# A change to a kernel

A Trainium2 kernel in raw Bass. Each change is traced through the code before it is run; then its result is given, and at the end why.

## The inputs

From the reference program:

~~~python
kernel_name = 'mk_adaln_d1_jaxref_r8_2cc42c'
~~~

The reference program's inputs, by name, type and shape:

~~~text
L0_attn_x: float32 [4, 512, 128]
L0_attn_Wq: float32 [128, 128]
L0_attn_bq: float32 [128]
L0_attn_Wk: float32 [128, 128]
L0_attn_bk: float32 [128]
L0_attn_Wv: float32 [128, 128]
L0_attn_bv: float32 [128]
L0_attn_Wo: float32 [128, 128]
L0_attn_bo: float32 [128]
L0_ffn_Wm: float32 [128, 128]
L0_ffn_bm: float32 [128]
L0_ffn_expert_emb: float32 [16, 16]
L0_ffn_W1: float32 [16, 16, 64]
L0_ffn_b1: float32 [16, 64]
L0_ffn_W2: float32 [16, 64, 16]
L0_ffn_b2: float32 [16, 16]
L0_ffn_Wo: float32 [128, 128]
L0_ffn_bo: float32 [128]
L0_c: float32 [4, 128]
L0_wmod: float32 [128, 768]
~~~

## The kernel

This version passes the check below. Parts that the changes do not touch are left out, as marked.

~~~python
from contextlib import ExitStack
import numpy as np
import concourse.bass as bass
from concourse import mybir
ALU = mybir.AluOpType
ACT = mybir.ActivationFunctionType
AX = mybir.AxisListType
BF16 = mybir.dt.bfloat16
F32 = mybir.dt.float32
P = 128
NB, T, D = 4, 512, 128
TT = T // P
NH, HS = 16, 8
NR = HS // 2
NP = NH // 2
BLK = 64
NS = T // BLK
NG = 2
GP = NP // NG
VW = P // GP
FH, FD, NE, FI = 8, 16, 16, 64
# ... lines 22 to 29 left out
PARTS_R = (0, 1, 2, 0, 1, 0)
# ... lines 31 to 43 left out
LN_LINKS, ROPE_LINKS, SHIFT_LINKS, NORM_LINKS, SPLIT_LINKS, ROUTE_LINKS = 7, 4, 4, 2, 3, (0, 5, 10, 14)
# ... lines 45 to 59 left out
STEPS = [(2 * q + hp, half) for q in range(FH // 4) for half in range(2) for hp in range(2)]
EH = NEP // 2
UNITS = NG * NU + len(STEPS) * EH
RING = 8
CONSUMED = NG * NSS + 2 * len(STEPS)
GMS = 2 * FH
HALVES = 2 * len(STEPS)
MAXIMA = [[("max", g, u) for u in range(len(MAX_UNITS))] for g in range(NG)]
MAXIMA = MAXIMA[0] + MAXIMA[1][:6] + [("mT", 0)] + MAXIMA[1][6:] + [("mT", 1)]
CHUNKS = {}
for t in range(2, HALVES + 1):
    CHUNKS[t] = MAXIMA[(len(MAXIMA) - 1) * (t - 2) // (HALVES - 1):(len(MAXIMA) - 1) * (t - 1) // (HALVES - 1)]
CHUNKS[HALVES + 1] = MAXIMA[-1:]
CB0_AT = HALVES - 2
CB0_LATE, CB1_EARLY = HALVES - 1, HALVES - 1
# ... lines 75 to 77 left out
UNITS0 = [[("max", g, u) for u in range(len(MAX_UNITS))] for g in range(NG)]
# ... lines 79 to 81 left out
def slots():
    order = [("early", k) for k in range(2)]
    late = []
    for g in range(NG):
        for i in range(NSS):
            order += [(part, g, u) for u in range(NU) if SCORE_UNITS[u][0] == i and (g or u >= EARLY) for part in ("half", "scores")]
# ... lines 88 to 91 left out
def columns_of(slot):
    if slot[0] == "early":
        return EARLY * T
    if slot[0] in ("half", "scores"):
# ... lines 96 to 107 left out
def opening():
    def ahead(uses):
        return [("second", use) for use in uses]
    parts = [PREPARE + ["v"] + ahead(PREPARE), ALONE]
    parts += [[use if phase == "first" else (phase, use) for uses in WOVEN.values() for phase, use in uses]]
    parts[2] += ahead(["v", ("oT", 0), ("oT", 1)])
    parts += [ahead(LEFT[:-2]), ahead(LEFT[-2:])]
# ... lines 115 to 127 left out
for t in range(2, HALVES + 2):
    MIDDLE += ["cb0"] * (t == CB0_AT) + CHUNKS[t]
MIDDLE += ["cb1", "fo"]
MISC = {("first", 0): OPENING, ("loop", 0): MIDDLE, ("loop", 1): MIDDLE,
# ... lines 132 to 136 left out
for phase, uses in MISC.items():
# ... lines 138 to 140 left out
SOFT, EXPERT = NG * NU, len(STEPS) * EH
CONSUMER = {"softmax": [u // NU * NSS + SCORE_UNITS[u % NU][0] for u in range(SOFT)],
            "experts": [2 * (u // EH) + 1 for u in range(EXPERT)]}
GROUPS = {"softmax": NG * NSS, "experts": 2 * len(STEPS)}
assert SOFT % 2 == 0 and EXPERT % 2 == 0
def softmax_at(m, turn=None):
    if turn is None and m == 0:
        return 0, 0, None
    b = m - 1 if turn is None else turn
    return UNITS * b + SOFT, CONSUMED * b + GROUPS["softmax"], "experts"
def experts_at(b, last=False):
    if last:
        return UNITS * b + SOFT, CONSUMED * b + GROUPS["softmax"], "experts"
    return UNITS * b + 2 * SOFT, CONSUMED * b + 2 * GROUPS["softmax"], "softmax"
# ... lines 155 to 158 left out
K_BLOCKS = [(c, a, j) for c, j in enumerate(PARTS_R) for a in range(2)]
STACKED = {"k_dense": 16 * NC, "q_block0": 16 * len(Q_BLOCKS[0]), "q_block1": 16 * len(Q_BLOCKS[1]), "q_dense": 16 * NC, "k_block": 32 * NC}
FROM_SCALAR = 3
ENDS = [("", slice(0, T // 2), slice(0, TT // 2)), ("+", slice(T // 2, T), slice(TT // 2, TT))]
CREDIT = {
    "misc_read": 2, "ring_read": 2, "nm_ready": NG,
    "k_dense_stacked": STACKED["k_dense"], "q_block0_stacked": 0, "q_block1_stacked": STACKED["q_block1"], "q_dense_stacked": STACKED["q_dense"],
    "k_block_stacked": 0, "shift_stacked0": 96,
    "shift_stacked1": 96, "t_stacked": 16 * NC, "gm_ready0": GMS // 2, "gm_ready1": GMS // 2, "biased": GMS // 2, "stored": 16,
}
def build(nc, x, pack_a, pack_b, pack_c, w1_rows, shift_ones, out):
    with ExitStack() as ctx:
        def sb(name, shape, dt=F32):
            return ctx.enter_context(nc.sbuf_tensor(name, shape, dt))
        big = ctx.enter_context(nc.psum_tensor("big", [P, 4, T], F32))
# ... lines 174 to 183 left out
        xs = sb("xs", [P, NB, TT, D])
# ... lines 185 to 187 left out
        minus_half = sb("minus_half", [P, TT])
# ... lines 189 to 200 left out
        stats = sb("stats", [P, 2, TT, 6])
        mean = sb("mean", [P, 2, TT])
        var = sb("var", [P, 2, TT])
        rpow = sb("rpow", [P, 2, TT])
        rtmp = sb("rtmp", [P, 2, TT])
        rstd = sb("rstd", [P, 2, TT])
        xn = sb("xn", [P, TT, D])
# ... lines 208 to 217 left out
        mx = sb("mx", [P, NG, GP, NS])
        nm = sb("nm", [GP * NS, NG, 3, P], BF16)
        nmr = sb("nmr", [GP * NS, P])
        ring = sb("ring", [P, RING, 2 * T])
        osb = sb("osb", [P, T])
        rden = sb("rden", [P, NG, TT * GP, 2])
        y = sb("y", [P, TT, NG, GP, 2, HS])
        yT = sb("yT", [P, T])
        xb = sb("xb", [P, TT, D])
        x1 = sb("x1", [P, TT, D])
        x1b = sb("x1b", [P, TT, D])
# ... lines 229 to 232 left out
        lg = sb("lg", [P, TT * FH, NE])
        ex = sb("ex", [P, TT * FH, NE])
        first = sb("first", [P, TT * FH, NE])
        second = sb("second", [P, TT * FH, NE])
        top = sb("top", [P, TT * FH])
        tot = sb("tot", [P, TT * FH])
        rtot = sb("rtot", [P, TT * FH])
# ... lines 240 to 248 left out
        osum_of = [t.rearrange("p (t h) e -> p t (h e)", t=TT) for t in lg_of]
# ... lines 250 to 261 left out
        s = {n: ctx.enter_context(nc.semaphore(n)) for n in (
            "a_loaded", "b_loaded", "c_loaded", "x0_loaded", "x1_loaded", "x_loaded", "w1_loaded", "ones_loaded",
            "nought_ready", "zeroed", "cleared", "k_block_cleared", "spare_cleared", "mod_linked", "marks", "tabled", "shapes_ready", "exp_ready", "abs_ready", "sil_ready", "mod_ready",
            "gates_filled", "gates_folded", "setup_link", "modb_ready", "w1_ready", "summed", "rows_cleared", "tokens_one",
            "var_ready", "pow_ready", "xn_ready", "out_gates", "w1_rounded", "w1_less", "expert_gates", "xb_ready", "x1b_ready",
            "misc_filled", "misc_read", "ring_filled", "ring_read", "consumed", "acc_read",
# ... lines 268 to 274 stand in the diff
            if here[0] in HOSTS:
                host = HOSTS[here[0]]
                return MISC_START[host] + MISC[host].index((here[0], name))
            return MISC_START[here] + MISC[here].index(name)
# ... lines 279 to 284 left out
        def wait_bank_free(eng, here, name):
            if here[0] in ("first", "second"):
                before = OPENING_PREVIOUS[use_of(here, name)]
                if before is not None:
                    eng.wait_ge(s["misc_read"], before + 1 + CREDIT["misc_read"])
# ... lines 290 to 293 left out
        def wait_read(eng, here, name):
            eng.wait_ge(s["misc_read"], use_of(here, name) + 1 + CREDIT["misc_read"])
        def wait_stacked(eng, stack, b):
            name = f"{stack}_stacked"
            if isinstance(b, int) and b * STACKED[stack] + CREDIT[name] == 0:
                return
            eng.wait_ge(s[name], b * STACKED[stack] + CREDIT[name])
# ... lines 301 to 307 left out
        def wait_softmax_over(eng, m, turn=None):
            if turn is not None:
                wait_consumed(eng, softmax_at(None, turn), GROUPS["softmax"] - 1)
            elif m:
                wait_consumed(eng, softmax_at(m - 1), GROUPS["softmax"] - 1)
# ... lines 313 to 321 left out
        def shift_rows(eng, b, g, halves=range(2)):
            eng.wait_ge(s["nm_ready"], b * NG + g + 1 + CREDIT["nm_ready"])
            for a in halves:
                for j in range(3):
                    r = 3 * a + j
                    eng.dma_start(q_dense_of[b][r:r + 1, GP * g:GP * g + GP, :],
                                  nm[:, g, j, BLK * a:BLK * a + BLK]).then_inc(shift_stacked[g], 16)
# ... lines 329 to 341 left out
        def _(sp):
            xv = x.rearrange("b (t p) d -> p b t d", p=P)
            sp.dma_start(xs[:, 0], xv[:, 0]).then_inc(s["x0_loaded"], 16)
            sp.dma_start(cc[:, :], pack_c).then_inc(s["c_loaded"], 16)
            sp.dma_start(ca[:, :], pack_a).then_inc(s["a_loaded"], 16)
            sp.dma_start(xs[:, 1], xv[:, 1]).then_inc(s["x1_loaded"], 16)
            sp.dma_start(w1f, w1_rows).then_inc(s["w1_loaded"], 16)
            sp.dma_start(cb[:, :], pack_b).then_inc(s["b_loaded"], 16)
            for b in range(2, NB):
                sp.dma_start(xs[:, b], xv[:, b]).then_inc(s["x_loaded"], 16)
            for n in ("k_dense_stacked", "q_block1_stacked", "q_dense_stacked", "shift_stacked0", "shift_stacked1", "t_stacked", "stored"):
                sp.sem_inc(s[n], CREDIT[n])
# ... lines 354 to 374 left out
            def stack_shift(b, groups=range(NG)):
# ... lines 376 to 384 left out
            def spread_weights(here, slots=range(GMS)):
                wait_read(sp, here, "wT")
                for n in slots:
                    h, half = weighted(n)
                    r = 32 * (h // 2) + 2 * (h % 2) + half
                    src = wT[r:r + 29:4, :].unsqueeze(1).to_broadcast([NE // 2, FD, T])
                    sp.dma_start(gm[:, n, :], src).then_inc(w_spread[n], 16)
            def store(here, unit="fo", tiles=slice(0, TT)):
# ... lines 393 to 412 left out
            for b in range(NB - 2):
                here = ("loop", b)
# ... lines 415 to 424 left out
            sp.wait_ge(s["tail_ones"], 1)
# ... lines 426 to 433 left out
            sp.wait_ge(s["stored"], 16 * (NB - 1 + len(ENDS)) + CREDIT["stored"])
        @block.gpsimd
        def _(pool):
# ... lines 437 to 445 left out
            def rsqrt(n, norm):
                pool.wait_ge(s["var_ready"], n + 1)
                pool.tensor_tensor(rpow[:, norm, :], var[:, norm, :], minus_half[:, :], ALU.pow).then_inc(s["pow_ready"], 1)
            rsqrt(0, 0)
# ... lines 450 to 462 left out
            def stack_q(b):
# ... lines 464 to 467 left out
                if b > 1:
                    pool.wait_ge(s["t_stacked"], 16 * NC * (b - 1) + CREDIT["t_stacked"])
# ... lines 470 to 477 left out
            def k_blocks(b, blocks):
                for c, a, j in blocks:
                    block_diagonal(pool, k_block_of[b], c, a, j, 64, "k_block")
            def cut_weights(k):
# ... lines 482 to 485 left out
                pool.tensor_tensor(rounded, w1p, less, ALU.mult).then_inc(s["w1_less"], 1)
# ... lines 487 to 491 left out
            def fold_gates(k):
                pool.wait_ge(s["abs_ready"], 2 * k + 2)
                pool.tensor_scalar(graw[k], graw[k], 0.0, 0.5, ALU.is_ge, ALU.subtract).then_inc(s["gates_folded"], 1)
                pool.tensor_scalar(gabs[k], gabs[k], 0.25, 2.0, ALU.max, ALU.mult).then_inc(s["gates_folded"], 1)
                pool.wait_ge(s["gates_folded"], 3 * k + 2)
                pool.tensor_tensor(gate[:, k, :, :], graw[k], gabs[k], ALU.mult).then_inc(s["gates_folded"], 1)
            def fold_out(b, here=None):
# ... lines 499 to 501 left out
                pool.tensor_tensor(wog[:, :], B["woT"], gate[:, 0, b, :], ALU.mult).then_inc(ready, 1)
                pool.tensor_tensor(bog[:, :], B["bout"], gate[:, 0, b, :], ALU.mult).then_inc(ready, 1)
                pool.wait_ge(ready, 2 * b + 2)
                pool.tensor_tensor(xb[:, :, :], xs[:, b, :, :],
                                   bog[:, :].unsqueeze(1).to_broadcast([P, TT, D]), ALU.add).then_inc(s["xb_ready"], 1)
            def fold_experts(here):
                b = here[1]
                pool.wait_ge(s["misc_read"], MISC_START[here] + CREDIT["misc_read"])
                ready = s["expert_gates"]
                pool.tensor_tensor(bofg[:, :], B["bof"], gate[:, 1, b, :], ALU.mult).then_inc(ready, 1)
                for k in range(2):
                    pool.tensor_tensor(wofg[:, k, :], wof[:, k, :], gate[:, 1, b, :], ALU.mult).then_inc(ready, 1)
            def add_bias(here):
# ... lines 515 to 517 left out
                pool.tensor_tensor(x1b[:, :, :], x1[:, :, :],
                                   bofg[:, :].unsqueeze(1).to_broadcast([P, TT, D]), ALU.add).then_inc(s["x1b_ready"], 1)
            def experts_out(b, blocks=(), between={}):
                blocks = list(blocks)
                for n in range(1, GMS, 2):
                    pool.wait_ge(w_spread[n], 16 * b + 32)
                    pool.wait_ge(s["gm_ready1"], b * (GMS // 2) + n // 2 + GMS // 2)
                    wait_taken(pool, b, n)
                    pool.tensor_tensor(gm[:, n, :], biased[n // 2 % 2], gm[:, n, :], ALU.mult).then_inc(s["gm_ready1"], 1)
                    k_blocks(b + 2, blocks[:2])
                    del blocks[:2]
                    if n in (7, 9):
# ... lines 530 to 535 stand in the diff
                    pool.tensor_tensor(gm[:, h, :], gm[:, h, :], gm[:, 4 + h, :], ALU.add).then_inc(s["summed"], 1)
                    pool.wait_ge(s["summed"], 4 * b + h + 1)
            pool.sem_inc(s["gm_ready1"], CREDIT["gm_ready1"])
            rsqrt(1, 0)
            stack_q(0)
            rsqrt(2, 0)
# ... lines 542 to 546 left out
            k_blocks(0, K_BLOCKS)
# ... lines 548 to 554 left out
            k_blocks(1, K_BLOCKS)
# ... lines 556 to 569 left out
            for b in range(NB - 2):
                here = ("loop", b)
                fold_experts(here)
                rsqrt(2 * b + 3, 1)
                wait_read(pool, here, "lg")
# ... lines 575 to 584 stand in the diff
            wait_read(pool, here, "lg")
            fold_out(NB - 1, here)
            add_bias(here)
            experts_out(NB - 2, between={5: lambda: rsqrt(2 * NB - 1, 1)})
# ... lines 589 to 593 left out
        def _(act):
            act.sem_inc(s["ring_read"], CREDIT["ring_read"])
            act.sem_inc(s["biased"], CREDIT["biased"])
# ... lines 597 to 601 left out
            act.activation(sil[:, 0, :], C["cT"], ACT.Exp, scale=-1.0).then_inc(s["exp_ready"], 1)
# ... lines 603 to 620 left out
            def transform(kind, phase, u, src, dst, func, scale):
                act.wait_ge(s["ring_filled"], phase[0] + u + 1)
                wait_slot_free(act, kind, phase, u)
                act.activation(dst, src, func, scale=scale).then_inc(s["ring_read"], 1)
            def turn(b, parts=range(3)):
                if 0 in parts:
                    for stack in ("q_block0", "q_block1", "k_block"):
# ... lines 628 to 632 left out
            def softmax(phase, between):
                for u in range(SOFT):
                    if u in between:
                        between[u]()
                    src = big[:, 2 * (u % 2):2 * (u % 2) + 2, :]
                    dst = ring[:, (phase[0] + u) % RING, :].rearrange("p (k w) -> p k w", k=2)
                    transform("softmax", phase, u, src, dst, ACT.Exp, SCALE)
            def take_sums(phase, groups=range(NG)):
# ... lines 641 to 643 left out
            def values(here, b, turn=None):
                wait_softmax_over(act, b, turn)
                act.wait_ge(s["misc_read"], use_of(here, "v") + CREDIT["misc_read"])
                wait_filled(act, here, "v")
                src = bank(here, "v").rearrange("q (s p d) -> q p s d", s=NS, p=NP)
                for a in range(2):
                    h = slice(BLK * a, BLK * a + BLK)
                    ins = act.copy(vals[h, :, :, (HS + 1) * a:(HS + 1) * a + HS], src[h])
                ins.then_inc(s["misc_read"], 1)
            def route(here):
                wait_read(act, here, "lg")
                act.activation(ex[:, :, :], lg_of[here[1]], ACT.Exp).then_inc(s["ex_ready"], 1)
            def load_table(func):
                act.activation(tabled[:, 0:1], minus_half[:, 0:1], func).then_inc(s["tabled"], 1)
            def add_bias(b, phase, n):
                _, half = weighted(n)
                wait_consumed(act, phase, n)
# ... lines 661 to 667 stand in the diff
                    src = big[:, 2 * (u % 2):2 * (u % 2) + 2, :]
                    dst = ring[:, (phase[0] + u) % RING, :].rearrange("p (k w) -> p k w", k=2)
                    if b == NB - 1 and u == EXPERT - 1:
                        for k in range(2):
                            transform("experts", phase, u, src[:, k], dst[:, k], ACT.Gelu, 1.0)
                    else:
                        transform("experts", phase, u, src, dst, ACT.Gelu, 1.0)
# ... lines 675 to 680 stand in the diff
                act.wait_ge(s["tabled"], k)
                load_table(func)
            def tail_route():
                change_table(2 * NB - 2, ACT.Exp)
                route(("tail", NB - 1))
                change_table(2 * NB - 1, ACT.Gelu)
            act.wait_ge(s["shapes_ready"], 1)
            load_table(ACT.Exp)
# ... lines 689 to 698 left out
            softmax(softmax_at(0), {})
            take_sums(softmax_at(0))
            values(("second", 0), 1)
            for b in range(NB - 2):
                softmax(softmax_at(None, b), {
                    TURN_AT[0]: lambda: turn(b + 2, [0]), TURN_AT[1]: lambda: turn(b + 2, [1]),
# ... lines 705 to 712 stand in the diff
            experts(NB - 2, experts_at(NB - 2), {2: lambda: take_sums(softmax_at(NB - 1), [1]), TAIL_ROUTE_AT: tail_route})
            experts(NB - 1, experts_at(NB - 1, last=True))
        @block.vector
        def _(dve):
            for n in ("misc_read", "nm_ready", "gm_ready0"):
                dve.sem_inc(s[n], CREDIT[n])
# ... lines 719 to 726 left out
            def route_links(b, part):
                done = [ROUTE_LINKS[part]]
                def link(ins):
                    done[0] += 1
                    assert done[0] <= ROUTE_LINKS[part + 1]
                    ins.then_inc(s["route_link"], 1)
                    dve.wait_ge(s["route_link"], b * ROUTE_LINKS[-1] + done[0])
# ... lines 734 to 740 left out
            def silu():
# ... lines 742 to 744 left out
                dve.tensor_tensor(sil[:, 2, :], sil[:, 0, :], C["cT"], ALU.mult).then_inc(s["sil_ready"], 1)
# ... lines 746 to 751 left out
            def pick_modulation(b, norm):
                dve.tensor_copy(modb[:, norm, :], mod[:, :, b]).then_inc(s["modb_ready"], 1)
            def statistics(src, b, n, norm, link):
                if b or norm:
                    pick_modulation(b, norm)
# ... lines 757 to 762 stand in the diff
                link(dve.scalar_tensor_tensor(out=var[:, norm, :], in0=dev_e, scalar=EPS * D, in1=dev_o,
                                              op0=ALU.add, op1=ALU.add))
                dve.tensor_scalar(mean[:, norm, :], mean[:, norm, :], 0.5, None, ALU.mult)
                link(dve.scalar_tensor_tensor(out=rtmp[:, norm, :], in0=rtmp[:, norm, :], scalar=0.25, in1=rtmp[:, norm, :],
                                              op0=ALU.mult, op1=ALU.mult))
# ... lines 768 to 773 stand in the diff
                link(dve.scalar_tensor_tensor(out=rtmp[:, norm, :], in0=rtmp[:, norm, :], scalar=-0.5, in1=var[:, norm, :],
# ... lines 775 to 784 stand in the diff
                wait_filled(dve, here, unit)
                dve.tensor_scalar(dst[:, :], bank(here, unit), scale, shift, ALU.mult, ALU.add).then_inc(s["misc_read"], 1)
            def cut(src, parts, link, done, halves=(0, 1)):
                if 0 in halves:
                    link(dve.tensor_copy(parts[0][:, :], src))
                    link(dve.tensor_tensor(rest[:, :], src, parts[0][:, :], ALU.subtract))
                if 1 in halves:
                    link(dve.tensor_copy(parts[1][:, :], rest[:, :]))
                    dve.tensor_tensor(parts[2][:, :], rest[:, :], parts[1][:, :], ALU.subtract).then_inc(s[done], 1)
            def rotate(here, b):
                link = links("rope_link", ROPE_LINKS, b)
                wait_filled(dve, here, "ue")
                dve.scalar_tensor_tensor(out=rot[:, :], in0=bank(here, "ue"), scalar=A["be"], in1=A["cos"],
                                         op0=ALU.add, op1=ALU.mult).then_inc(s["misc_read"], 1)
                wait_filled(dve, here, "uo")
                dve.scalar_tensor_tensor(out=rest[:, :], in0=bank(here, "uo"), scalar=A["bd"], in1=A["sin"],
                                         op0=ALU.add, op1=ALU.mult).then_inc(s["misc_read"], 1)
                wait_read(dve, here, "uo")
                link(dve.tensor_tensor(rot[:, :], rot[:, :], rest[:, :], ALU.subtract))
            def cut_rotated(b, half=None):
                if half != 1:
                    for stack in ("k_dense", "q_dense"):
# ... lines 807 to 811 left out
            def values(here):
                wait_filled(dve, here, "v")
                src = bank(here, "v").rearrange("q (s p d) -> q p s d", s=NS, p=NP)
                for a in range(2):
                    h = slice(BLK * a, BLK * a + BLK)
                    ins = dve.tensor_copy(vals[h, :, :, (HS + 1) * a:(HS + 1) * a + HS], src[h])
                ins.then_inc(s["misc_read"], 1)
            def maximum(here, g, u):
# ... lines 820 to 823 left out
                src = bank(here, unit)[:, 0:n * w].rearrange("p (n w) -> p n w", w=w)
                dve.tensor_reduce(mx[:, g, k:k + n, blk], src, AX.X, ALU.max).then_inc(s["misc_read"], 1)
# ... lines 826 to 829 left out
                    else:
                        shift(here, b, use[1])
            def shift(here, b, g):
                link = links("shift_link", SHIFT_LINKS, b, g, NG)
# ... lines 834 to 844 stand in the diff
                link = links("norm_link", NORM_LINKS, m, g, NG)
                unit = ("oT", g)
                wait_filled(dve, here, unit)
                rows = bank(here, unit).rearrange("p (k c) -> p k c", c=VW)[:, :, 0:2 * (HS + 1)]
                rows = rows.rearrange("p k (a d) -> p k a d", a=2)
                link(dve.reciprocal(rden[:, g], rows[:, :, :, HS]))
                dve.tensor_tensor(y[:, :, g], rows[:, :, :, 0:HS].rearrange("p (t k) a d -> p t k a d", k=GP),
                                  rden[:, g].rearrange("p (t k) a -> p t k a", k=GP).unsqueeze(4)
                                  .to_broadcast([P, TT, GP, 2, HS]),
                                  ALU.mult).then_inc(s["misc_read"], 1)
            def take_sum(m):
                wait_consumed(dve, softmax_at(m), NG * NSS - 1)
# ... lines 857 to 869 left out
            def tokens(here):
# ... lines 871 to 875 left out
                dve.wait_ge(s["t_stacked"], 16 * NC * b + CREDIT["t_stacked"])
                cut(tf[:, :], tp, link, "tp_ready")
            def route(here, parts=(0, 1, 2)):
                b, n = here[1], TT * FH
# ... lines 880 to 883 left out
                src = bank(here, "lg").rearrange("p (n e) -> p n e", e=NE)
                if 0 in parts:
                    link = route_links(b, 0)
                    wait_filled(dve, here, "lg")
                    link(dve.tensor_reduce(top[:, :], src, AX.X, ALU.max))
                    if here[0] != "tail":
                        dve.wait_ge(s["stored"], 16 * b + CREDIT["stored"])
                    dve.tensor_tensor(lg, src, wide(top), ALU.subtract).then_inc(s["misc_read"], 1)
                    wait_read(dve, here, "lg")
                    link(dve.scalar_tensor_tensor(out=first[:, :, :], in0=lg, scalar=0.0, in1=order,
                                                  op0=ALU.is_equal, op1=ALU.mult))
                    link(dve.tensor_reduce(top[:, :], first[:, :, :], AX.X, ALU.max))
                    link(dve.tensor_tensor(first[:, :, :], first[:, :, :], wide(top), ALU.is_equal))
                    link(dve.scalar_tensor_tensor(out=second[:, :, :], in0=first[:, :, :], scalar=TAKEN,
                                                  in1=lg, op0=ALU.mult, op1=ALU.add))
                if 1 in parts:
# ... lines 900 to 902 left out
                    link(dve.tensor_tensor(second[:, :, :], second[:, :, :], order, ALU.mult))
                    link(dve.tensor_reduce(top[:, :], second[:, :, :], AX.X, ALU.max))
                    link(dve.tensor_tensor(second[:, :, :], second[:, :, :], wide(top), ALU.is_equal))
                if 2 in parts:
# ... lines 907 to 911 left out
                    link(dve.tensor_tensor(first[:, :, :], first[:, :, :], ex[:, :, :], ALU.mult))
                    scattered = second[:, :, :].rearrange("p (q g) c -> p q (g c)", g=2)
                    scattered = scattered.rearrange("p q (e r f) -> p q r f e", r=2, f=2)
                    for r in range(2):
                        ins = dve.tensor_tensor(scattered[:, :, r], first[:, r::2, :].rearrange("p q (f e) -> p q f e", f=2),
                                          rtot[:, r::2].unsqueeze(2).unsqueeze(3).to_broadcast([P, n // 2, 2, NE // 2]), ALU.mult)
# ... lines 918 to 927 left out
            def product(n, half, cols):
                return dve.scalar_tensor_tensor(out=gm[:, n, cols], in0=acc[:, n % 2, cols], scalar=B["b2"][:, half:half + 1],
                                                in1=gm[:, n, cols], op0=ALU.add, op1=ALU.mult)
# ... lines 931 to 935 left out
            def experts_out(here, phase, ahead=False, between={}, cb0_at=CB0_AT):
                b = here[1]
                for n in range(GMS):
                    if n % 2 == 0 or b >= SHARED:
                        _, half = weighted(n)
                        wait_consumed(dve, phase, n)
                        dve.wait_ge(w_spread[n], 16 * b + 32)
                        if here[0] == "last" and n == GMS - 1:
                            for _, cols, _ in ENDS:
                                product(n, half, cols).then_inc(s["gm_ready1"], 1)
                        else:
                            product(n, half, slice(0, T)).then_inc(s[f"gm_ready{n % 2}"], 1)
                    if n + 2 == cb0_at:
                        comb(here, 0)
                    if ahead:
                        maxima(here, b + 2, CHUNKS[n + 2])
                    if n in between:
                        between[n]()
                if here[0] == "last":
                    dve.wait_ge(s["x1b_ready"], b + 1)
                    for part, cols, _ in ENDS:
                        comb(here, 1, part, cols)
                    for part, cols, _ in ENDS:
                        sum_up(here, part, cols)
                    return
                if GMS in between:
                    between[GMS]()
# ... lines 963 to 968 stand in the diff
            dve.wait_ge(s["x0_loaded"], 16)
            norm_link = links("ln_link", 2 * NB * LN_LINKS, 0)
            statistics(xs[:, 0], 0, 0, 0, norm_link)
            silu()
            normalise(xs[:, 0], 0, 0, norm_link)
            modulation()
            pick_modulation(0, 0)
# ... lines 976 to 979 left out
            statistics(xs[:, 1], 1, 1, 0, norm_link)
            rotate(here, 0)
            cut_rotated(0)
            normalise(xs[:, 1], 1, 0, norm_link)
            ones_for_sums()
            values(here)
            modulate(0, hT, ahead, "xT", 1)
            wait_read(dve, ahead, "xT")
            dve.wait_ge(s["x_loaded"], 16 * (NB - 2))
            statistics(xs[:, 2], 2, 2, 0, norm_link)
            rotate(ahead, 1)
# ... lines 991 to 993 left out
            for uses in WOVEN.values():
                for phase, use in uses:
                    if phase == "first":
                        maxima(here, 0, [use])
                    else:
                        maxima(ahead, 1, [use])
            normalise(xs[:, 2], 2, 0, norm_link)
            wait_read(dve, ahead, "v")
            divide(ahead, 0, 0)
            divide(ahead, 0, 1)
            maxima(ahead, 1, LEFT)
            for b in range(NB - 2):
                here = ("loop", b)
# ... lines 1007 to 1009 left out
                statistics(x1, b, 2 * b + 3, 1, norm_link)
                rotate(here, b + 2)
                normalise(x1, 2 * b + 3, 1, norm_link)
                cut_rotated(b + 2, 0)
                modulate(1, hT2, here, "x1T", 2 * b + 3)
                cut_rotated(b + 2, 1)
                tokens(here)
                route(here)
# ... lines 1018 to 1030 stand in the diff
            statistics(x1, NB - 2, 2 * NB - 2, 1, norm_link)
            normalise(x1, 2 * NB - 2, 1, norm_link)
            modulate(1, hT2, here, "x1T", 2 * NB - 2)
            tokens(here)
# ... lines 1035 to 1038 left out
            dve.memset(dense0[96:P].rearrange("r h t -> r (h t)").bitcast(F32), BF16_ONES).then_inc(s["tail_ones"], 1)
            tail = ("tail", NB - 1)
            def tail_residual():
                residual(tail)
                statistics(x1, NB - 1, 2 * NB - 1, 1, norm_link)
# ... lines 1044 to 1046 left out
            experts_out(here, experts_at(NB - 2), between={
                0: lambda: turn_output(tail), 2: tail_residual, 5: lambda: normalise(x1, 2 * NB - 1, 1, norm_link),
                7: tail_tokens, 9: lambda: route(tail, [0]), 11: lambda: route(tail, [1]),
                13: lambda: route(tail, [2]), GMS: lambda: take_weights(tail)}, cb0_at=CB0_LATE)
            experts_out(("last", NB - 1), experts_at(NB - 1, last=True))
        @block.tensor
        def _(pe):
# ... lines 1054 to 1069 left out
            def transposed(here, unit, tiles):
                wait_bank_free(pe, here, unit)
                for t, src in enumerate(tiles):
                    ins = pe.transpose(bank(here, unit)[0:P, P * t:P * t + P], src, ident[:, :])
                filled(ins)
            def norm1(here, n):
                pe.wait_ge(s["xn_ready"], n + 1)
                transposed(here, "xT", [xn[:, t, :] for t in range(TT)])
# ... lines 1078 to 1082 left out
            def values(here):
                wait_bank_free(pe, here, "v")
                half = D // 2
                for blk in range(NS):
                    for a in range(2):
                        ins = matmul(bank(here, "v")[BLK * a:BLK * a + BLK, half * blk:half * blk + half],
                                     hT[:, BLK * blk:BLK * blk + BLK], A["wv"][:, half * a:half * a + half])
                filled(ins)
# ... lines 1091 to 1114 left out
            def scores(m, phase, u, halfway=None):
                g = u // NU
                pe.wait_ge(s["ring_read"], phase[0] + u + 1)
                for bank, items in enumerate(SCORE_UNITS[u % NU][1]):
                    dst = big[:, 2 * (u % 2) + bank, :]
                    for j, (k, blk, at) in enumerate(items):
                        p, w = GP * g + k, T - BLK * blk
                        matmul(dst[:, at:at + w], blocks(k_block_of[m], p, blk), q_dense_of[m][:, p, BLK * blk:T], start=(j == 0), stop=False)
                    n, apart = len(items), items[-1][2] or BLK
                    diagonals = dst[:, 0:n * apart].rearrange("p (n w) -> p n w", w=apart)[:, :, 0:BLK]
                    ins = matmul(diagonals, identb[:, :],
                                 earlier_query[:, :].unsqueeze(1).to_broadcast([P, n, BLK]), start=False)
                    if halfway and not bank:
                        halfway()
                ins.then_inc(s["ring_filled"], 1)
            def weigh(m, phase, g, i):
                last = max(u for u in range(NU) if SCORE_UNITS[u][0] == i)
                pe.wait_ge(s["ring_read"], phase[0] + g * NU + last + 1 + CREDIT["ring_read"])
                if g == 0 and i == 0 and m < len(LAST_IN_ACC):
                    pe.wait_ge(s["misc_read"], LAST_IN_ACC[m] + 1 + CREDIT["misc_read"])
                if i == 0 and phase[2]:
                    pe.wait_ge(s["acc_read"], NG * m)
# ... lines 1137 to 1140 left out
                        ins = matmul(acc[VW * k:VW * k + VW, g, BLK * blk:T], vals[:, GP * g + k, blk, :],
                                     ring[:, (phase[0] + g * NU + u) % RING, at:at + T - BLK * blk],
                                     start=(i == 0), stop=(i == NSS - 1))
                ins.then_inc(s["consumed"], 1)
# ... lines 1145 to 1155 stand in the diff
                late = []
                for g in range(NG):
                    if g:
                        pe.wait_ge(shift_stacked[g], 96 * (m + 1) + CREDIT["shift_stacked0"])
                    for i in range(NSS):
                        for u in range(NU):
                            if SCORE_UNITS[u][0] == i and (g or u >= EARLY):
                                scores(m, phase, g * NU + u, between.get(("half", g, u)))
                                if ("scores", g, u) in between:
                                    between["scores", g, u]()
                        late.append((g, i))
                        if len(late) > 2:
                            was = late.pop(0)
                            weigh(m, phase, *was)
                            if ("weigh", *was) in between:
                                between["weigh", *was]()
                        if (g, i) in between:
                            between[g, i]()
                for was in late:
                    weigh(m, phase, *was)
            def turn_output(here):
                transposed(here, "yT", [y[:, t].rearrange("p g k a d -> p (g k a d)") for t in range(TT)])
            def project_out(here):
# ... lines 1179 to 1181 left out
                for t in range(TT):
                    ins = matmul(bank(here, "ao")[:, D * t:D * t + D], yT_of[here[1]][:, P * t:P * t + P], wog[:, :])
                filled(ins)
            def turn_residual(here, n):
                pe.wait_ge(s["xn_ready"], n + 1)
                transposed(here, "x1T", [xn[:, t, :] for t in range(TT)])
# ... lines 1188 to 1191 left out
            def logits(here):
                wait_bank_free(pe, here, "lg")
                wait_read(pe, here, "tT")
                for t in range(TT):
                    ins = matmul(bank(here, "lg")[:, P * t:P * t + P], tf[:, P * t:P * t + P], B["emb"])
                filled(ins)
            def routed(here):
                pe.wait_ge(s["w_ready"], here[1] + 1)
                transposed(here, "wT", [second[:, FH * t:FH * t + FH, :].rearrange("p h e -> p (h e)") for t in range(TT)])
# ... lines 1201 to 1208 left out
            def outputs(b, phase, sums_read, step, k):
# ... lines 1210 to 1213 left out
                pe.wait_ge(s["ring_read"], phase[0] + u0 + EH + CREDIT["ring_read"] + (1 if halved else 0))
# ... lines 1215 to 1241 left out
            def fold(here, part="", tiles=range(TT)):
# ... lines 1243 to 1249 left out
            def wait_tokens(b):
                pe.wait_ge(s["w1_ready"], 1)
                pe.wait_ge(s["tokens_one"], 1)
                pe.wait_ge(s["t_stacked"], 16 * NC * (b + 1) + CREDIT["t_stacked"])
            def experts(here, phase, sums_read, ahead=False, next_sums=None, begun=0, between={}, before_fo=(), cb0_at=CB0_AT):
# ... lines 1255 to 1257 left out
                for t in range(begun, HALVES + 2):
                    step, k = t // 2, t % 2
                    units = CHUNKS[t - 1] if t >= 3 and ahead else []
                    if step < len(STEPS):
                        hidden(b, phase, step, 2 * k)
                    maxima(here, units[:1])
                    if step < len(STEPS):
                        hidden(b, phase, step, 2 * k + 1)
# ... lines 1266 to 1271 stand in the diff
                        values(here)
                    elif t == 1:
                        sums_out(here, next_sums, 1)
                    if t == 2 and begun:
                        outputs(b, phase, sums_read, 0, 0)
                    elif t == 2:
                        if ahead:
# ... lines 1279 to 1286 left out
                    if t in between:
                        between[t]()
                    if t == cb0_at:
                        combine(here, 0, 0)
                    if t == CB1_EARLY and not ahead:
# ... lines 1292 to 1296 left out
                        combine(here, 1, 1, part, cols)
                    for part, _, tiles in ENDS:
                        fold(here, part, range(tiles.start, tiles.stop))
                    return
# ... lines 1301 to 1308 stand in the diff
                    early_scores(b + 2, softmax_at(None, b + 1), 1)
                if before_fo:
                    before_fo[1]()
                fold(here)
# ... lines 1313 to 1316 left out
            values(here)
            gates()
            pe.wait_ge(s["shapes_ready"], 7)
            ahead = ("second", 0)
            norm1(ahead, 1)
            project(ahead)
# ... lines 1323 to 1327 left out
            def woven(slot):
                def step():
# ... lines 1330 to 1333 left out
                    maxima(ahead, [use for phase, use in WOVEN[slot] if phase == "second"])
                return step
            for k in range(2):
                early_scores(0, softmax_at(0), k)
                woven(("early", k))()
            softmax(0, softmax_at(0), {slot: woven(slot) for slot in WOVEN})
            values(ahead)
            pe.wait_ge(s["ones_loaded"], 32)
            early_scores(1, softmax_at(1), 0)
            for g in range(NG):
                sums_out(ahead, 0, g)
            maxima(ahead, LEFT[:4])
            early_scores(1, softmax_at(1), 1)
            maxima(ahead, LEFT[4:])
            for b in range(NB - 2):
                here = ("loop", b)
# ... lines 1350 to 1353 left out
                softmax(b + 1, softmax_at(None, b), {
                    ("scores", 0, EARLY): first_links, ("scores", 0, EARLY + 1): lambda: project(here),
                    ("scores", 0, 8): lambda: turn_residual(here, 2 * b + 3),
                    ("scores", 1, 0): lambda: tokens(here), (1, 0): lambda: logits(here),
                    (1, 3): lambda: sums_out(here, b + 1, 0)})
                experts(here, experts_at(b), NG * b + 2 * NG, ahead=True, next_sums=b + 1)
            here = ("late", NB - 2)
            turn_output(here)
            softmax(NB - 1, softmax_at(NB - 1), {
                ("scores", 0, EARLY): lambda: project_out(here), ("scores", 1, 0): lambda: turn_residual(here, 2 * NB - 2),
                (1, 0): lambda: tokens(here), ("scores", 1, 3): lambda: logits(here),
                (1, 3): lambda: sums_out(here, NB - 1, 0)})
            tail, last = ("tail", NB - 1), experts_at(NB - 1, last=True)
# ... lines 1367 to 1377 left out
            experts(here, experts_at(NB - 2), NG * NB, next_sums=NB - 1, between={
# ... lines 1379 to 1381 left out
            experts(("last", NB - 1), last, NG * NB, begun=2)
# ... lines 1383 to 1448 left out
~~~

## The check

Each version is built for the chip and then run in the instruction-level simulator with its race detector on. The run must end, and the outputs must be finite and agree with the reference within bounds. A version can fail by a data race, a semaphore race, a deadlock, NaN or inf, wrong values, a read of memory that it has not written, or a refusal by the build. The simulator fills memory that was never written with NaN and refuses most reads of bytes that still belong to an earlier tile.

## Change 1, to the kernel above

~~~diff
--- before.py
+++ after.py
@@ -268,7 +268,7 @@
             "qk_ready", "qk_turned", "k_dense_stacked", "q_block0_stacked", "q_block1_stacked", "q_dense_stacked", "k_block_stacked", "nm_ready",
             "shift_stacked0", "shift_stacked1", "tp_ready", "t_stacked", "ex_ready", "w_ready",
             "gm_ready0", "gm_ready1", "biased", "stored", "ln_link", "rope_link", "shift_link", "norm_link", "split_link",
-            "route_link", "tail_ones")}
+            "route_link", "tail_ones", "nmr_ready", "nm_rounded")}
         w_spread = [ctx.enter_context(nc.semaphore(f"w_spread{k}")) for k in range(GMS)]
         shift_stacked = [s["shift_stacked0"], s["shift_stacked1"]]
         def use_of(here, name):
@@ -530,6 +530,11 @@
                         sum_halves(b, range(n - 7, n - 5))
                     if n in between:
                         between[n]()
+            def shift_rest(b):
+                pool.wait_ge(s["nmr_ready"], b - 1)
+                pool.tensor_copy(nm[:, 0, 1, :], nmr[:, :]).then_inc(s["nm_rounded"], 1)
+                pool.wait_ge(s["nm_rounded"], b - 1)
+                pool.tensor_tensor(nm[:, 0, 2, :], nmr[:, :], nm[:, 0, 1, :], ALU.subtract).then_inc(s["nm_ready"], 1)
             def sum_halves(b, heads):
                 for h in heads:
                     wait_weighted(pool, b, 4 + h)
@@ -575,10 +580,8 @@
                 fold_out(b + 1, here)
                 add_bias(here)
                 stack_q(b + 2)
-                if b + 3 < NB:
-                    rsqrt(2 * b + 4, 0)
                 stack_k(b + 2, b)
-                experts_out(b, K_BLOCKS)
+                experts_out(b, K_BLOCKS, {9: lambda: shift_rest(b + 2), 11: lambda: rsqrt(2 * b + 4, 0) if b + 3 < NB else None})
             here = ("late", NB - 2)
             fold_experts(here)
             rsqrt(2 * NB - 2, 1)
@@ -661,7 +664,7 @@
                 wait_weighted(act, b, n - 4)
                 act.activation(biased[n // 2 % 2], acc[:, 1, :], ACT.Identity,
                                bias=B["b2"][:, half:half + 1]).then_inc(s["biased"], 1)
-            def experts(b, phase, between={}):
+            def experts(b, phase, between={}, ending=None):
                 for u in range(EXPERT):
                     if u in between:
                         between[u]()
@@ -675,6 +678,8 @@
                     n = u // 2 - 2
                     if b < SHARED and u % 2 and n > 0 and n % 2:
                         add_bias(b, phase, n)
+                if ending:
+                    ending()
                 if b < SHARED:
                     add_bias(b, phase, GMS - 1)
             def change_table(k, func):
@@ -705,8 +710,7 @@
                     TURN_AT[2]: lambda: turn(b + 2, [2]), SUM_AT: lambda: take_sums(softmax_at(None, b), [0]),
                     ROUTE_AT: lambda: route(("loop", b))})
                 change_table(2 * b + 1, ACT.Gelu)
-                experts(b, experts_at(b), {4: lambda: values(("loop", b), b + 2, b)})
-                change_table(2 * b + 2, ACT.Exp)
+                experts(b, experts_at(b), {4: lambda: values(("loop", b), b + 2, b)}, ending=lambda: change_table(2 * b + 2, ACT.Exp))
             softmax(softmax_at(NB - 1), {SUM_AT: lambda: take_sums(softmax_at(NB - 1), [0]),
                                          ROUTE_AT: lambda: route(("late", NB - 2))})
             change_table(2 * NB - 3, ACT.Gelu)
@@ -757,6 +761,8 @@
                 for t in range(TT):
                     ins = dve.bn_stats(stats[:, norm, t, :], src[:, t, :])
                 link(ins)
+                variance(norm, link)
+            def variance(norm, link):
                 _, mean_e, dev_e, _, mean_o, dev_o = (stats[:, norm, :, k] for k in range(6))
                 link(dve.tensor_tensor(rtmp[:, norm, :], mean_e, mean_o, ALU.subtract))
                 dve.tensor_tensor(mean[:, norm, :], mean_e, mean_o, ALU.add)
@@ -768,6 +774,14 @@
                 dve.scalar_tensor_tensor(out=var[:, norm, :], in0=var[:, norm, :], scalar=1.0 / D, in1=rtmp[:, norm, :],
                                          op0=ALU.mult, op1=ALU.add).then_inc(s["var_ready"], 1)
             def normalise(src, n, norm, link):
+                root(n, norm, link)
+                for t in range(TT):
+                    ins = normal(src, norm, t)
+                ins.then_inc(s["xn_ready"], 1)
+            def normal(src, norm, t):
+                return dve.tensor_scalar(xn[:, t, :], src[:, t, :], mean[:, norm, t:t + 1], rstd[:, norm, t:t + 1],
+                                         ALU.subtract, ALU.mult)
+            def root(n, norm, link):
                 dve.wait_ge(s["var_ready"], n + 1)
                 dve.wait_ge(s["pow_ready"], n + 1)
                 link(dve.tensor_tensor(rtmp[:, norm, :], rpow[:, norm, :], rpow[:, norm, :], ALU.mult))
@@ -775,10 +789,6 @@
                                               op0=ALU.mult, op1=ALU.mult))
                 link(dve.scalar_tensor_tensor(out=rstd[:, norm, :], in0=rtmp[:, norm, :], scalar=1.5, in1=rpow[:, norm, :],
                                               op0=ALU.add, op1=ALU.mult))
-                for t in range(TT):
-                    ins = dve.tensor_scalar(xn[:, t, :], src[:, t, :], mean[:, norm, t:t + 1], rstd[:, norm, t:t + 1],
-                                            ALU.subtract, ALU.mult)
-                ins.then_inc(s["xn_ready"], 1)
             def modulate(norm, dst, here, unit, n):
                 scale, shift = modb[:, norm, 3 * norm + 1:3 * norm + 2], modb[:, norm, 3 * norm:3 * norm + 1]
                 dve.wait_ge(s["modb_ready"], n + 1)
@@ -834,11 +844,16 @@
                 unit = ("mT", g)
                 wait_filled(dve, here, unit)
                 dve.wait_ge(shift_stacked[g], 96 * b + CREDIT["shift_stacked0"])
+                if here[0] == "loop" and g:
+                    dve.wait_ge(s["nm_ready"], b * NG + g + CREDIT["nm_ready"])
                 src = bank(here, unit)[0:GP * NS, 0:P]
                 link(dve.tensor_scalar(nm[:, g, 0, :], src, -1.0, None, ALU.mult))
                 dve.scalar_tensor_tensor(out=nmr[:, :], in0=src, scalar=-1.0, in1=nm[:, g, 0, :],
                                          op0=ALU.mult, op1=ALU.subtract).then_inc(s["misc_read"], 1)
                 wait_read(dve, here, unit)
+                if here[0] == "loop" and g == 0:
+                    dve.sem_inc(s["nmr_ready"], 1)
+                    return
                 link(dve.tensor_copy(nm[:, g, 1, :], nmr[:, :]))
                 dve.tensor_tensor(nm[:, g, 2, :], nmr[:, :], nm[:, g, 1, :], ALU.subtract).then_inc(s["nm_ready"], 1)
             def divide(here, m, g):
@@ -963,6 +978,21 @@
                 comb(here, 1)
                 dve.wait_ge(s["x1b_ready"], b + 1)
                 sum_up(here)
+            def norm_parts(b):
+                src, n = xs[:, b], 2 * b - 2
+                def first_tiles():
+                    pick_modulation(b, 0)
+                    for t in range(2):
+                        dve.bn_stats(stats[:, 0, t, :], src[:, t, :])
+                def last_tiles():
+                    dve.bn_stats(stats[:, 0, 2, :], src[:, 2, :])
+                    norm_link(dve.bn_stats(stats[:, 0, 3, :], src[:, 3, :]))
+                def begin():
+                    root(n, 0, norm_link)
+                    normal(src, 0, 0)
+                return {3: first_tiles, 5: last_tiles, 7: lambda: variance(0, norm_link), 12: begin,
+                        13: lambda: normal(src, 0, 1), 14: lambda: normal(src, 0, 2),
+                        15: lambda: normal(src, 0, 3).then_inc(s["xn_ready"], 1)}
             for k in range(GMS):
                 dve.sem_inc(w_spread[k], 16)
             here, ahead = ("first", 0), ("second", 0)
@@ -1018,13 +1048,9 @@
                 divide(here, b + 1, 0)
                 take_sum(b + 1)
                 take_weights(here)
-                if b + 3 < NB:
-                    statistics(xs[:, b + 3], b + 3, 2 * b + 4, 0, norm_link)
                 wait_read(dve, here, "v")
                 divide(here, b + 1, 1)
-                if b + 3 < NB:
-                    normalise(xs[:, b + 3], 2 * b + 4, 0, norm_link)
-                experts_out(here, experts_at(b), ahead=True)
+                experts_out(here, experts_at(b), ahead=True, between=norm_parts(b + 3) if b + 3 < NB else {})
             here = ("late", NB - 2)
             turn_output(here)
             residual(here)
@@ -1145,11 +1171,13 @@
             def sums_out(here, m, g):
                 pe.wait_ge(s["acc_read"], NG * m + g + 1)
                 transposed(here, ("oT", g), [sums[g][:, P * t:P * t + P] for t in range(TT)])
+            def wait_scores(m):
+                wait_stacked(pe, "q_dense", m + 1)
+                wait_stacked(pe, "k_block", m + 1)
+                pe.wait_ge(shift_stacked[0], 96 * (m + 1) + CREDIT["shift_stacked0"])
             def early_scores(m, phase, k):
                 if k == 0:
-                    wait_stacked(pe, "q_dense", m + 1)
-                    wait_stacked(pe, "k_block", m + 1)
-                    pe.wait_ge(shift_stacked[0], 96 * (m + 1) + CREDIT["shift_stacked0"])
+                    wait_scores(m)
                 for u in range(EARLY // 2 * k, EARLY // 2 * (k + 1)):
                     scores(m, phase, u)
             def softmax(m, phase, between):
@@ -1266,6 +1294,9 @@
                     maxima(here, units[1:2])
                     if t >= 3:
                         outputs(b, phase, sums_read, step - 1, k)
+                    if t == HALVES and ahead:
+                        wait_scores(b + 2)
+                        scores(b + 2, softmax_at(None, b + 1), 0)
                     maxima(here, units[2:])
                     if t == 1 and ahead:
                         routed(here)
@@ -1301,8 +1332,8 @@
                 if before_fo:
                     before_fo[0]()
                 if ahead:
+                    scores(b + 2, softmax_at(None, b + 1), 1)
                     maxima(here, CHUNKS[HALVES + 1])
-                    early_scores(b + 2, softmax_at(None, b + 1), 0)
                     combine(here, 1, 0)
                 combine(here, 1, 1)
                 if ahead:
~~~

### Trace

1. The hunks, in order.
- Semaphores: `nmr_ready` and `nm_rounded` are added.
- Pool: new `shift_rest(b)` reads `nmr`, writes `nm[:, 0, 1]` and `nm[:, 0, 2]`, and increments `nm_rounded` and `nm_ready`.
- Pool loop: `rsqrt(2 * b + 4, 0)` moves into `experts_out` at key 11, with `shift_rest(b + 2)` at key 9.
- ACT: `experts` gains `ending`, so the Exp table change runs before the last `add_bias`.
- DVE: `statistics` is split to expose `variance`; `normalise` is split into `root` and `normal` (`stats`, `mean`, `var`, `rtmp`, `rstd`, `xn`).
- DVE `shift`: a wait on `nm_ready` for loop g=1, and an early return for loop g=0 after incrementing `nmr_ready`.
- DVE: `norm_parts` spreads the norm over `experts_out` slots 3, 5, 7, 12 to 15; the two block calls leave the loop.
- PE: `wait_scores` is split off; score unit 0 moves to t = 16 and unit 1 comes before the last maxima.

2. Pool `shift_rest`. Calls come with b = 2 and 3. `pool.wait_ge(s["nmr_ready"], b - 1)` asks for 1, then 2. DVE increments once per loop turn for g=0, so 1, then 2. `nm_rounded` is likewise 1, then 2, from its own copy. Both are met. All operands are in SBUF, so the Trainium skill's ban on GpSimd access to PSUM is not touched. The copy and the subtraction use the same partitions from 0, and a wait stands between them. This part closes.

3. Is `nmr` complete when Pool reads it? The DVE write carries `.then_inc(s["misc_read"], 1)`, and `wait_read(dve, here, unit)` precedes `dve.sem_inc(s["nmr_ready"], 1)`. The Trainium skill's PSUM page warns that a trailing sequencer increment is no completion signal by itself; here the wait for the instruction's completion precedes it. Old readers of `nm[:, 0]` are the shift DMAs, and DVE waits `shift_stacked[g]` at `96 * b + CREDIT` before the handoff. This closes.

4. Can DVE g=1 overwrite `nmr` while Pool reads it? The new wait for batch 2, g=1 is 2*2 + 1 + 2 = 7. Credit 2, four shifts of batches 0 and 1, and Pool's g=0 increment give 7. For batch 3 it is 3*2 + 1 + 2 = 9, and the supply is 2 + 6 + 1 = 9. DVE's own g=1 increment comes only after that wait, so no other increment can stand in. The order `nmr`, Pool read, DVE overwrite closes.

5. Links in `shift`. The closure is `links("shift_link", SHIFT_LINKS, b, g, NG)` with SHIFT_LINKS = 4 and NG = 2. The passing function calls `link` twice: on the `nm[:, g, 0]` write and on `dve.tensor_copy(nm[:, g, 1, :], nmr[:, :])`. Two groups of two make 4 per batch, the constant. The sister call `links("norm_link", NORM_LINKS, m, g, NG)` has one `link` per group and constant 2, the same rule. The call hands in b and g, so the base should be b * 4 + g * 2. The visible `route_links` also waits at `b * ROUTE_LINKS[-1] + done[0]`. The body of `links` is left out, so its arithmetic is inferred from these agreements.

6. Does the early return change the count? Batches 0 and 1 use phases `first` and `second`, so they take the full path: 8 increments. Batch 2, g=0: base 8, one `link`, the semaphore reaches 9 and the wait for 9 passes. Then `return` skips the second `link`. Pool's copy increments `nm_rounded`, not `shift_link`. Batch 2, g=1: base 8 + 2 = 10, and its first `link` waits for 11. The semaphore stood at 9 and this instruction makes it 10. No other printed line increments `shift_link`, and SHIFT_LINKS is not altered. DVE would stay at 10 against 11.

7. Could the base be something else? A base of (b*NG + g)*4 would ask for 5 in batch 0, g=1 with only 3 supplied, and the passing version would hang. A closure that counts globally would need neither b nor g; it would avoid the fault, but the arguments and the fitting constants speak against it. The `ln_link` use differs: one closure with base 0 is shared by all norms, and it can be spread without a shortfall. Its total stays 7 per norm: one for stats, three in `variance`, three in `root`.

8. Is that place reached, or does another cycle stop the loop earlier? `MAXIMA[-1:]` is `("mT", 1)`, handled at n + 2 = 17, so n = 15. `("mT", 0)` lies earlier in the chunks. Pool waits at key 9 for it, and DVE does not need Pool's later work to reach that chunk; `comb(here, 0)` comes after it, at n = 12, and its body is left out. DVE `begin` at 12 waits `pow_ready`, supplied by Pool's key 11 after key 9. Variance at slot 7 is earlier. No cycle shows in the printed lines.

9. The spread norm. `first_tiles` and `last_tiles` write four separate `stats` tiles; only the last carries a link. This is the old arrangement, where the last of four carried it, with other DVE work between. `root` waits both `var_ready` and `pow_ready`, n = 2b + 4 for loop b = 0, which is the n Pool passes. The last `normal` increments `xn_ready` once. `xn` was transposed for x1 before `modulate(1, hT2, here, "x1T", ...)`, so its old reader has finished. This closes.

10. PE. At t = HALVES = 16 the last hidden units have been issued at t = 15. `scores` unit 0 waits `ring_read` at phase[0] + 1, so with credit 2 the previous user of its pair of `big` banks has been read. `wait_scores` keeps the three waits of `early_scores`. The g=0 rows it needs come from Pool's `nm_ready`, which does not depend on the g=1 shift. Unit 1 follows in unit order. Nothing here fails first.

11. ACT. The Exp change precedes an Identity activation. The Trainium skill's ScalarE page says cheap functions such as copy and identity are in every set, so the values stand. The `tabled` sequence is unchanged.

12. Weighing. The buffer handoff of `nmr` is ordered. The fault is the missing second `link` for loop g=0: DVE waits in loop turn 0, batch 2, g=1, for `shift_link` 11 with 10 supplied. It needs no particular schedule and stops the run before the next batch is finished. What remains uncertain is the unprinted body of `links`. The forecast is a deadlock.

Verdict before the run: it deadlocks (chance of passing: 13 in 100).

### Result

The version deadlocked.

~~~text
DeadlockException: Deadlock detected!
simulate(): machine quiescent with 14 timeline(s) still parked — deadlock:
  Core 0: DVE waits for an instruction of its own.
  Core 0: DVE is stuck at I-2224 (TensorScalarPtr, kernel.py:851): shift_link (Sem164) is 10 and must be >= 11. DVE I-2226 (TensorCopy, kernel.py:857) would add 1, but comes 1 instruction after this wait, on the same engine; 3 more instructions would add to it.
  Core 0: SP is stuck at I-212 (DMACopy, kernel.py:327): nm_ready (Sem151) is 7 and must be >= 8. PL I-667 (TensorTensor, kernel.py:537) would add 1
~~~

## Trying a fix

Step 6 found it: for batch 2, g=1, DVE's `shift_link` stands at 10 and needs 11, because the early return for g=0 skips its second link. The return must supply that count; `SHIFT_LINKS` cannot shrink, since `first` and `second` use all four.

~~~diff
--- before.py
+++ after.py
@@ -853,4 +853,5 @@
                 wait_read(dve, here, unit)
                 if here[0] == "loop" and g == 0:
+                    dve.sem_inc(s["shift_link"], 1)
                     dve.sem_inc(s["nmr_ready"], 1)
                     return
~~~

Batch 2, g=0 now leaves `shift_link` at 10, and the two links of g=1 reach 11 and 12, so batch 3 starts from its base. The increment follows DVE's wait for 9 on the same engine and does not replace a data wait, because g=1 still waits for Pool's `nm_ready`. What the deadlock may have hidden is the rest of the change: the moved scores, the spread norm and the earlier table change. A pass is likelier than not. Chance of passing: 77 in 100.

The patched version passed the check.

The pass confirms that the one missing increment was the whole fault under this check; the patched version was not run on a chip. It cures the fault: the count is restored, while Pool's `nm_rounded` still orders the copy before the subtraction. It adds no wait and takes back no hunk. The moved scores, the spread norm and the earlier table change passed only together, so none is proven alone.

## Why change 1 failed

The rule is that every group must leave the full share of increments that the base of the next group assumes. It comes from `SHIFT_LINKS` and `NG` and the arguments of `links`; its body is left out, and the runs bear the rule out. Before the change every call of `shift` ran both `link` calls.

On a chip (not run) the same in-order engine would wait on the same missing increment and hang.

The trace in hindsight. The forecast of a deadlock was right. Step 6 decided it, and its numbers are those of the message. Step 5 set up the links per group, and step 7 rejected the rival bases. These steps rested on the left-out body of `links`, as steps 5, 7 and 12 say; the result fits a base that depends on batch and group. Step 8 left the body of `comb` open; the pass of the patched version shows no such cycle, and it also bears out the handoff of `nmr` in steps 3 and 4, in the simulator only.

To carry over. When a change alters how many linked instructions a group runs, for example by an early return, recount the increments of the link semaphore per group against the share that the base of the next group assumes, and check the first wait of that group.
